# A change to a kernel

A Trainium2 kernel in raw Bass. Each change is traced through the code before it is run; then its result is given, and at the end why.

## The inputs

The reference program's inputs, by name, type and shape:

~~~text
L0_attn_x: float32 [2, 2048, 256]
L0_attn_ln_gamma: float32 [256]
L0_attn_ln_beta: float32 [256]
L0_attn_W_in: float32 [1024, 256]
L0_attn_conv_w: float32 [512, 1, 4]
L0_attn_conv_b: float32 [512]
L0_attn_W_out: float32 [256, 512]
L0_attn_A: float32 [16, 16]
L0_attn_Bm: float32 [16, 512]
L0_attn_Cm: float32 [16, 512]
L0_ffn_Wq: float32 [256, 512]
L0_ffn_bq: float32 [512]
L0_ffn_bn_gamma: float32 [64]
L0_ffn_bn_beta: float32 [64]
L0_ffn_sub_key0: float32 [32, 32]
L0_ffn_sub_key1: float32 [32, 32]
L0_ffn_expert_down: float32 [256, 256]
L0_ffn_expert_up: float32 [256, 256]
L1_attn_Wq: float32 [256, 256]
L1_attn_bq: float32 [256]
L1_attn_Wk: float32 [256, 256]
L1_attn_bk: float32 [256]
L1_attn_Wv: float32 [256, 256]
L1_attn_bv: float32 [256]
L1_attn_Wo: float32 [256, 256]
L1_attn_bo: float32 [256]
L1_ffn_gate_w: float32 [8, 256]
L1_ffn_gate_b: float32 [8]
L1_ffn_w1: float32 [8, 256, 1024]
L1_ffn_b1: float32 [8, 1024]
L1_ffn_w2: float32 [8, 1024, 256]
L1_ffn_b2: float32 [8, 256]
~~~

## The kernel

This version passes the check below. Parts that the changes do not touch are left out, as marked.

~~~python
from contextlib import ExitStack
import numpy as np
import concourse.bass as bass
from concourse import mybir
F32 = mybir.dt.float32
BF16 = mybir.dt.bfloat16
I32 = mybir.dt.int32
U32 = mybir.dt.uint32
ALU = mybir.AluOpType
ACT = mybir.ActivationFunctionType
AX_X = mybir.AxisListType.X
P = 128
BATCH, SEQ, D = 2, 2048, 256
# ... lines 14 to 18 left out
DC = D // P
# ... lines 20 to 37 left out
EXPERTS, FF, CAP = 8, 1024, 640
CT = CAP // P
FC = FF // P
SLOTS = EXPERTS * CAP
PARTS_Q = (0, 0, 1, 1, 0, 2)
PARTS_K = (0, 1, 0, 1, 2, 0)
def program(nc, inp, out):
    ctx = ExitStack()
    with ctx:
        def sem(name):
            return ctx.enter_context(nc.semaphore(name))
        def keep(name, shape, dt=F32):
            return ctx.enter_context(nc.sbuf_tensor(name, shape, dt))
        res = keep("res", [P, TILES, D])
        ident = keep("ident", [P, P])
# ... lines 53 to 63 left out
        with ExitStack() as c0:
            normT = c0.enter_context(nc.sbuf_tensor("normT", [P, DC, TOK], F32))
            with ExitStack() as c1:
                ssmT = c1.enter_context(nc.sbuf_tensor("ssmT", [P, DC, TOK], F32))
                norm_first(nc, sem, inp, res, normT, ssmT, ident, identb, weights)
                ssm(nc, sem, res, normT, ssmT, weights, keys, moe_in)
            product_keys(nc, sem, res, normT, ident, weights, keys)
# ... lines 71 to 73 left out
        with ExitStack() as c2:
            logits = c2.enter_context(nc.sbuf_tensor("logits", [P, TILES, EXPERTS], F32))
            places = Places(nc, sem, inp, c2)
            norm_project(nc, sem, inp, res, rows, ident, rowsT, v_pad, logits, places)
            operands = Operands(nc, sem, ahead, rowsT, v_pad)
            route(nc, sem, logits, weight, gather_at, scatter_at, places, operands, identb)
        with ExitStack() as c3:
            wo = c3.enter_context(nc.sbuf_tensor("wo", [P, DC, D], F32))
            attention(nc, sem, inp, res, operands, rows, scatter_at, moe_in, wo, ident, identb)
# ... lines 83 to 85 left out
            attention_out(nc, sem, res, ctxt, wo, ident, experts)
        moe(nc, sem, inp, res, weight, gather_at, moe_out, ident, out, experts)
# ... lines 88 to 97 left out
class Weights:
    def __init__(self, nc, sem, stack, inp):
        def sb(name, shape):
            return stack.enter_context(nc.sbuf_tensor("w_" + name, shape, F32, side="right"))
# ... lines 102 to 142 left out
def norm_first(nc, sem, inp, res, normT, ssmT, ident, identb, weights):
    x = inp["x"].rearrange("b (t p) d -> p (b t) d", p=P)
    with ExitStack() as c:
        def sb(name, shape, dt=F32):
            return c.enter_context(nc.sbuf_tensor("n1_" + name, shape, dt))
# ... lines 148 to 161 left out
        with nc.Block() as block:
            @block.sync
            def _(sp):
                for h in range(2):
                    sp.dma_start(res[:, h * SUB:(h + 1) * SUB, :], x[:, h * SUB:(h + 1) * SUB, :]).then_inc(x_in[h], 16)
                for t, src in ((ident, inp["c_ident"]), (gb, inp["gb"])):
                    sp.dma_start(t[:], src).then_inc(const_in, 16)
                with sp.Fori(1, BLOCKS // 2) as jj:
# ... lines 170 to 175 left out
            def _(pool):
                weights.clear(nc.gpsimd)
                with pool.Fori(0, BLOCKS // 2) as jj:
# ... lines 179 to 184 left out
            def _(dve):
# ... lines 186 to 189 left out
                def statistics(j, h, jj):
# ... lines 191 to 194 left out
                    if not isinstance(j, int) or j > 0:
# ... lines 196 to 223 left out
                def two_blocks(jj, final):
                    for h in range(2):
                        j = jj * 2 + h
                        if not (final and h):
# ... lines 228 to 230 left out
                with dve.Fori(0, BLOCKS // 2 - 1) as jj:
# ... lines 232 to 234 left out
            def _(pe):
# ... lines 236 to 238 left out
                with pe.Fori(0, BLOCKS // 2) as jj:
                    for h in range(2):
# ... lines 241 to 243 left out
                        for d in range(DC):
                            for s in range(SUB):
                                last = nc.tensor.transpose(ps[:, h, d, s * P:(s + 1) * P], xn[:, h, s, d * P:(d + 1) * P], ident[:])
# ... lines 247 to 249 left out
                        for d in range(DC):
                            for s in range(SUB):
                                last = nc.tensor.transpose(ps[:, h, DC + d, s * P:(s + 1) * P], x2[:, h, s, d * P:(d + 1) * P], ident[:])
                        last.then_inc(turned2, 1)
            @block.scalar
            def _(act):
                act.wait_ge(const_in, 32)
                nc.scalar.activation(identb[:], ident[:], ACT.Copy)
# ... lines 258 to 260 left out
                def two_blocks(jj, final):
                    for h in range(2):
                        j = jj * 2 + h
                        if not (final and h):
# ... lines 265 to 272 left out
                with act.Fori(0, BLOCKS // 2 - 1) as jj:
                    two_blocks(jj, False)
                two_blocks(BLOCKS // 2 - 1, True)
class KeyStats:
    def __init__(self, nc, sem, stack):
        def sb(name, shape):
            return stack.enter_context(nc.sbuf_tensor("ks_" + name, shape, F32, side="right"))
# ... lines 280 to 345 left out
def ssm(nc, sem, res, normT, ssmT, weights, keys, moe_in):
    w_in, w_ine, w_out, bmT = weights.w_in, weights.w_ine, weights.w_out, weights.bmT
    cm, own, cw, pw, inner = weights.cm, weights.own, weights.cw, weights.pw, weights.inner
    with ExitStack() as c:
        def sb(name, shape, dt=F32):
            return c.enter_context(nc.sbuf_tensor("ss_" + name, shape, dt))
# ... lines 352 to 468 left out
        c_made, c_left, o_made, o_left = sem("mx_c_made"), sem("mx_c_left"), sem("mx_o_made"), sem("mx_o_left")
        own_ok = sem("mx_own_ok")
        halo_ok, conv_ok, gate_ok, silu_ok, y_ok = (sem("mx_" + n) for n in ("halo_ok", "conv_ok", "gate_ok", "silu_ok", "y_ok"))
        with nc.Block() as block:
            @block.tensor
            def _(pe):
# ... lines 475 to 487 left out
                def finish(j, more):
# ... lines 489 to 495 left out
                    for s in range(SUB):
                        pe.wait_ge(o_left, j * SUB + s + 1)
# ... lines 498 to 502 left out
                with pe.Fori(0, BLOCKS - 1) as j:
# ... lines 504 to 506 left out
            def _(act):
# ... lines 508 to 524 left out
                with act.Fori(0, BLOCKS) as j:
                    enter(j)
            @block.vector
            def _(dve):
                dve.nop().then_inc(o_made, 1)
                dve.nop().then_inc(c_left, 2)
                dve.nop().then_inc(o_left, 2)
# ... lines 532 to 548 left out
                def finish(j, more):
# ... lines 550 to 560 left out
                    for s in range(SUB):
                        dve.wait_ge(o_made, j * SUB + s + 2)
                        row = res[:, bass.ds(j * SUB + s, 1), :].rearrange("p a n -> p (a n)")
                        nc.vector.tensor_tensor(row, row, pC[:, s % 2, 0:D], ALU.add).then_inc(o_left, 1)
# ... lines 565 to 567 left out
                with dve.Fori(0, BLOCKS - 1) as j:
                    finish(j, True)
                finish(BLOCKS - 1, False)
def product_keys(nc, sem, res, normT, ident, weights, stats):
# ... lines 572 to 574 left out
    with ExitStack() as c:
        def sb(name, shape, dt=F32):
            return c.enter_context(nc.sbuf_tensor("pk_" + name, shape, dt))
# ... lines 578 to 587 left out
        both = sb("both", [P, 2, PK_HEADS])
# ... lines 589 to 598 left out
        pT = c.enter_context(nc.psum_tensor("pk_pT", [P, BLK], F32))
        pO = c.enter_context(nc.psum_tensor("pk_pO", [P, BLK], F32))
        turned = pT[:].rearrange("p (e t) -> p e t", e=DC)
        names = ("relay", "piece", "piece_out", "sq_ok", "n2_ok", "root_ok", "inv_ok", "sc_ok", "s_ok", "ex_ok", "search",
                 "a0_ok", "multiplied", "prod_ok", "summed", "wt_ok", "turn_ok", "gw_ok", "o_ok", "o_left")
        (relay, piece, piece_out, sq_ok, n2_ok, root_ok, inv_ok, sc_ok, s_ok, ex_ok, search,
         a0_ok, multiplied, prod_ok, summed, wt_ok, turn_ok, gw_ok, o_ok, o_left) = (sem("pk_" + n) for n in names)
        def rounds(engine, step):
            with engine.Fori(0, PAIRS // 4 - 1) as jj:
# ... lines 608 to 611 left out
        with nc.Block() as block:
            @block.tensor
            def _(pe):
# ... lines 615 to 618 left out
                pe.nop().then_inc(o_left, 1)
# ... lines 620 to 644 left out
                def step(n, b, i, final):
                    if i % 2 and not final:
                        norms(b + 2 + i // 2)
                    if i % 2 == 0 and not final:
                        pieces(b + 2 + i // 2, range(QCH))
                    if not (final and i >= 1):
# ... lines 651 to 653 left out
                    for t in range(2):
                        for e in range(DC):
                            last = nc.tensor.transpose(turned[:, e, t * P:(t + 1) * P], wt[:, t, e * P:(e + 1) * P], ident[:])
                    last.then_inc(turn_ok, 1)
                    pe.wait_ge(gw_ok, n + 2)
                    pe.wait_ge(o_left, n + 1)
# ... lines 660 to 664 left out
                    if i % 2 == 0 and not final:
# ... lines 666 to 677 left out
            def _(act):
                def queries(b, h):
                    if not isinstance(b, int) or b > 1:
# ... lines 681 to 686 left out
                    if not isinstance(b, int) or b > 0:
                        act.wait_ge(n2_ok, b)
                    nc.scalar.activation(qs[:], qn[:, h], ACT.Square).then_inc(sq_ok, 1)
                def roots(b, h):
                    act.wait_ge(n2_ok, b + 1)
                    if not isinstance(b, int) or b > 1:
                        act.wait_ge(inv_ok, b * 2 - 2)
                    nc.scalar.activation(nrm[:, h, :], pN[:, 0:SUB * SETS], ACT.Sqrt).then_inc(root_ok, 1)
                def gates(b, h):
                    if not isinstance(b, int) or b > 1:
# ... lines 697 to 700 left out
                def exps(k, slot):
                    act.wait_ge(s_ok, k + 2)
                    if not isinstance(k, int) or k > 1:
                        act.wait_ge(prod_ok, k * 2 - 2)
                    nc.scalar.activation(ex[:, slot], s_[:, slot], ACT.Exp).then_inc(ex_ok, 1)
                def step(n, b, i, final):
                    if i % 2 == 0 and not final:
                        queries(b + 2 + i // 2, i // 2)
                    if not (final and i >= 2):
                        exps(n + 2, i % 2)
                    if i % 2 and not final:
# ... lines 712 to 723 left out
            def _(pool):
                with pool.Fori(0, PAIRS // 2) as kk:
# ... lines 726 to 739 left out
            def _(dve):
# ... lines 741 to 750 left out
                def scale(k, b, h, slot):
                    dve.wait_ge(sc_ok, k + 1)
                    dve.wait_ge(inv_ok, b * 2 + 2)
                    if not isinstance(k, int) or k > 1:
# ... lines 755 to 820 left out
                def leave(n, b, h, p):
# ... lines 822 to 824 left out
                    nc.vector.tensor_tensor(gw[:], g[:, h, :, p * 2 * P:(p + 1) * 2 * P], turned, ALU.mult).then_inc(gw_ok, 1)
                def onto_res(n):
                    dve.wait_ge(o_ok, n + 2)
                    rows = res[:, bass.ds(n * 2, 2), :]
                    nc.vector.tensor_tensor(rows, rows, pO[:].rearrange("p (t d) -> p t d", t=2), ALU.add).then_inc(o_left, 1)
                def step(n, b, i, final):
                    after = not (final and i == 3)
                    if after:
                        pair = Search(n + 1, (i + 1) % 2)
                        pair.best()
                    if not (final and i >= 2):
# ... lines 836 to 840 left out
                    if after:
                        pair.only_four()
                    add_heads(n, 0)
                    if after:
                        pair.mark()
                        pair.mask()
                    add_heads(n, 1)
                    add_last(n)
                    if after:
                        pair.sums()
                    leave(n, b + i // 2, i // 2, i % 2)
                    if after:
                        pair.shares()
                        pair.rest()
# ... lines 855 to 858 left out
                pair = Search(0, 0)
                pair.best()
                scale(1, 0, 0, 1)
                for stage in (pair.only_four, pair.mark, pair.mask, pair.sums, pair.shares, pair.rest):
                    stage()
                rounds(dve, step)
def norm_project(nc, sem, inp, res, rows, ident, rowsT, v_pad, logits, places):
    with ExitStack() as c:
        def sb(name, shape, dt=F32):
            return c.enter_context(nc.sbuf_tensor("pj_" + name, shape, dt))
# ... lines 869 to 873 left out
        xT = sb("xT", [P, 2, DC, BLK])
        w = [sb("w" + n, [P, DC, D]) for n in "qk"]
        wv = sb("wv", [P, DC, D + EXPERTS])
        b = [sb("b" + n, [P, 2]) for n in "qk"]
        bv = sb("bv", [P, D])
        gate_b = sb("gate_b", [P, EXPERTS])
        cos = sb("cos", [P, BATCH, SEQ])
        sin = sb("sin", [P, BATCH, SEQ])
        turn = sb("turn", [P, 4, BLK])
# ... lines 883 to 886 left out
        pT = c.enter_context(nc.psum_tensor("pj_pT", [P, DC, BLK], F32))
        pE = c.enter_context(nc.psum_tensor("pj_pE", [P, 4, BLK], F32))
        pV = c.enter_context(nc.psum_tensor("pj_pV", [P, 2, BLK], F32))
        (w_ok, stat, var_ok, std_ok, xn_ok, turned, kept, x_ok, p_ok, p_left, v_ok, v_left, rot, r_ok, part0, part1,
         part2, rest1, padded, store_free, relay) = (sem("pj_" + n) for n in (
             "w_ok", "stat", "var_ok", "std_ok", "xn_ok", "turned", "kept", "x_ok", "p_ok", "p_left", "v_ok", "v_left",
# ... lines 893 to 898 left out
        loads = [(w[0][:], inp["Wq"]), (w[1][:], inp["Wk"]), (wv[:, :, 0:D], inp["Wv"]), (wv[:, :, D:], inp["gate"]),
                 (b[0][:], inp["bq"]), (b[1][:], inp["bk"]), (bv[:], inp["bv"].broadcast_to((P, D))),
                 (gate_b[:], inp["gate_b"].broadcast_to((P, EXPERTS)))]
        assert BATCH == 2 and BLOCKS == 8
        W_ALL = 16 * len(loads)
        with nc.Block() as block:
            @block.sync
            def _(sp):
# ... lines 907 to 916 left out
                with sp.Fori(0, BATCH) as bt:
                    with sp.Fori(0, PB // 2) as ii:
# ... lines 919 to 937 left out
            def _(pool):
# ... lines 939 to 944 left out
                with pool.Fori(0, BLOCKS // 2) as jj:
# ... lines 946 to 954 left out
            def _(act):
# ... lines 956 to 964 left out
                def turn(n, h):
                    act.wait_ge(turned, n + 2)
                    if not isinstance(n, int) or n > 1:
                        act.wait_ge(v_ok, (n - 1) * SUB + 1)
                    nc.scalar.activation(xT[:, h], pT[:], ACT.Copy).then_inc(x_ok, 1)
# ... lines 970 to 975 left out
                def two_blocks(jj, final):
                    for h in range(2):
                        j = jj * 2 + h
                        more = not (final and h)
                        if more:
                            keep(j + 1)
                            turn(j + 1, 1 - h)
# ... lines 983 to 987 left out
                        if not final:
# ... lines 989 to 991 left out
                turn(0, 0)
                root(1)
                with act.Fori(0, BLOCKS // 2 - 1) as jj:
# ... lines 995 to 997 left out
            def _(pe):
                pe.nop().then_inc(x_ok, 1)
                def transposes(n):
                    pe.wait_ge(xn_ok, n * SUB + SUB)
                    pe.wait_ge(x_ok, n + 1)
                    for d in range(DC):
                        for s in range(SUB):
                            last = nc.tensor.transpose(pT[:, d, s * P:(s + 1) * P], xn[:, s, d * P:(d + 1) * P], ident[:])
                    last.then_inc(turned, 1)
                def two_blocks(jj, final):
                    for h in range(2):
                        j = jj * 2 + h
                        pe.wait_ge(x_ok, j + 2)
                        for qk in range(2):
                            pe.wait_ge(p_left, j * 2 + qk + 1)
                            for eo in range(2):
                                for d in range(DC):
                                    last = nc.tensor.matmul(pE[:, qk * 2 + eo, :], w[qk][:, d, eo * P:(eo + 1) * P], xT[:, h, d, :],
                                                            start=d == 0, stop=d == DC - 1)
                            last.then_inc(p_ok, 1)
                            if qk == 0 and not (final and h):
                                transposes(j + 1)
                        for s in range(SUB):
                            pe.wait_ge(v_left, (j * SUB + s) * 2 + 1)
                            for d in range(DC):
                                last = nc.tensor.matmul(pV[:, s % 2, 0:D + EXPERTS], xT[:, h, d, s * P:(s + 1) * P], wv[:, d, :],
# ... lines 1024 to 1027 left out
                with pe.Fori(0, BLOCKS // 2 - 1) as jj:
# ... lines 1029 to 1031 left out
            def _(dve):
                dve.nop().then_inc(turned, 1)
# ... lines 1034 to 1038 left out
                def variance(n):
                    if not isinstance(n, int) or n > 0:
# ... lines 1041 to 1050 left out
                def normalise(n):
# ... lines 1052 to 1054 left out
                    dve.wait_ge(turned, n + 1)
# ... lines 1056 to 1060 left out
                def rotate(j, qk):
# ... lines 1062 to 1065 left out
                    for k, (eo, table) in enumerate(((0, cos), (0, sin), (1, sin), (1, cos))):
                        nc.vector.scalar_tensor_tensor(turn[:, k, :], pE[:, qk * 2 + eo, :], b[qk][:, eo:eo + 1],
# ... lines 1068 to 1071 left out
                    nc.vector.tensor_tensor(r[:, qk], turn[:, 0:2, :], turn[:, 2:4, :], ALU.subtract).then_inc(r_ok, 1)
                def two_blocks(jj, final):
                    dve.wait_ge(tables, jj + 1)
                    for h in range(2):
                        j = jj * 2 + h
                        if not (final and h):
# ... lines 1078 to 1081 left out
                        for s in range(SUB):
# ... lines 1083 to 1086 left out
                            nc.vector.tensor_tensor(lg, pV[:, s % 2, D:D + EXPERTS], gate_b[:], ALU.add).then_inc(v_left, 1)
                        if not final:
# ... lines 1089 to 1094 left out
                with dve.Fori(0, BLOCKS // 2 - 1) as jj:
                    two_blocks(jj, False)
                two_blocks(BLOCKS // 2 - 1, True)
class Operands:
    def __init__(self, nc, sem, stack, rowsT, v_pad):
        def sb(name, shape, dt):
            return stack.enter_context(nc.sbuf_tensor("op_" + name, shape, dt, side="right"))
# ... lines 1102 to 1114 left out
class Places:
    def __init__(self, nc, sem, inp, stack):
        def sb(name, shape):
            return stack.enter_context(nc.sbuf_tensor("pl_" + name, shape, F32))
        self.inp = inp
        self.before = sb("before", [P, P])
        self.ones = sb("ones", [P, P])
        self.expert = sb("expert", [P, EXPERTS])
# ... lines 1123 to 1128 left out
def route(nc, sem, logits, weight, gather_at, scatter_at, places, operands, identb):
    TE = TILES * EXPERTS
    with ExitStack() as c:
        def sb(name, shape, dt=F32):
            return c.enter_context(nc.sbuf_tensor("rt_" + name, shape, dt))
        before, ones, expert, trash, w_ok = places.before, places.ones, places.expert, places.trash, places.ok
        e = sb("e", [P, TILES, EXPERTS])
        hot = sb("hot", [P, TILES, EXPERTS])
        cand = sb("cand", [P, TILES, EXPERTS])
        sums = sb("sums", [P, 2, TILES, EXPERTS])
        at = sb("at", [P, TILES, EXPERTS])
# ... lines 1140 to 1143 left out
        with nc.Block() as block:
# ... lines 1145 to 1165 left out
            def _(dve):
# ... lines 1167 to 1169 left out
                def by_token(k):
                    return v[:, k, :].unsqueeze(2).broadcast_to((P, TILES, EXPERTS))
                per_expert = expert[:].unsqueeze(1).broadcast_to((P, TILES, EXPERTS))
# ... lines 1173 to 1176 left out
                then(nc.vector.tensor_scalar(cand[:], hot[:], -float(EXPERTS), None, ALU.mult))
# ... lines 1178 to 1180 left out
                then(nc.vector.tensor_scalar(v[:, IDX, :], v[:, IDX, :], float(EXPERTS), None, ALU.add))
# ... lines 1182 to 1186 left out
                then(nc.vector.tensor_copy(sums[:, 0, 1:, :], pc[:, 1, 0:TE].rearrange("p (t e) -> p t e", e=EXPERTS)[:, :TILES - 1]))
# ... lines 1188 to 1192 left out
                then(nc.vector.tensor_tensor(at[:], sums[:, cur], pc[:, 0, 0:TE].rearrange("p (t e) -> p t e", e=EXPERTS), ALU.add))
# ... lines 1194 to 1210 left out
def attention_timeline():
# ... lines 1212 to 1214 left out
    ready, turn = [], None
    for s in range(2):
# ... lines 1217 to 1223 left out
        for n in mine:
# ... lines 1225 to 1230 left out
            for pair in range(2):
                events.append(("S", n + 1, pair))
# ... lines 1233 to 1238 left out
            if turn is not None:
                events.append(("T", turn))
                turn = None
            events.append(("V", n))
            if n + 1 == len(steps) or steps[n + 1][:2] != steps[n][:2]:
                turn = 4 * s + steps[n][1]
                events.append(("O", turn))
# ... lines 1246 to 1252 left out
    events.append(("T", turn))
# ... lines 1254 to 1256 left out
def attention(nc, sem, inp, res, operands, rows, scatter_at, moe_in, wo, ident, identb):
# ... lines 1258 to 1272 left out
    with ExitStack() as c:
        def sb(name, shape, dt=F32):
            return c.enter_context(nc.sbuf_tensor("at_" + name, shape, dt))
# ... lines 1276 to 1291 left out
        names = ("w_ok", "masks_ok", "m_made", "m_left", "neg_ok", "row_made", "row_ok", "row_in",
                 "s_made", "p_ok", "pv", "o_ok", "turned", "inv_ok", "ctx_ok", "relay", "clean", "sent")
        (w_ok, masks_ok, m_made, m_left, neg_ok, row_made, row_ok, row_in,
         s_made, p_ok, pv, o_ok, turned, inv_ok, ctx_ok, relay, clean, sent) = (sem("at_" + n) for n in names)
        g_in, G_IN = operands.g_in, operands.per_group
        with nc.Block() as block:
            @block.sync
            def _(sp):
# ... lines 1300 to 1303 left out
                with sp.Fori(1, ROUNDS) as rnd:
# ... lines 1305 to 1308 left out
            def _(pool):
# ... lines 1310 to 1320 left out
                with pool.Fori(0, ROUNDS - 1) as rnd:
# ... lines 1322 to 1330 left out
            def _(pe):
# ... lines 1332 to 1358 left out
                def scores(rnd, step, pair):
                    s, qt, kt = STEPS[step % len(STEPS)]
                    n = rnd * len(STEPS) + step
                    if kt == 0 and pair == 0:
# ... lines 1363 to 1366 left out
                    pe.wait_ge(p_ok, n * 2 + pair + 1)
                    for x in range(2):
                        h = pair * 2 + x
                        last = nc.tensor.matmul(pS[:, pair, x, r * P:], k[0:ROWS, s, h, kt * P:(kt + 1) * P],
                                                q[0:ROWS, s, h, qt * BLK + r * P:(qt + 1) * BLK], start=True, stop=not diag)
                        if diag:
                            last = nc.tensor.matmul(pS[:, pair, x, r * P:(r + 1) * P], identb[:], mask_q, start=False, stop=True)
# ... lines 1374 to 1386 left out
                def turn_out(n, rows):
# ... lines 1388 to 1390 left out
                    for qs in range(SUB):
                        last = nc.tensor.transpose(pR[:, qs * P:(qs + 1) * P], o[:, qs * P:(qs + 1) * P], ident[:])
                    last.then_inc(turned, 1)
# ... lines 1394 to 1398 left out
                for pair in range(2):
                    scores(0, 0, pair)
                def one_round(rnd, final):
                    first = rnd * ITEMS
                    rows, turns, slot1 = AHEAD, 0, False
                    for e in EVENTS:
                        if final and last_round(e):
# ... lines 1406 to 1422 left out
                with pe.Fori(0, ROUNDS - 1) as rnd:
# ... lines 1424 to 1426 left out
            def _(act):
# ... lines 1428 to 1431 left out
                def exps(rnd, step, pair):
# ... lines 1433 to 1435 left out
                    act.wait_ge(s_made, n * 2 + pair + 1)
                    if pair == 0:
                        act.wait_ge(pv, n + 1)
                    nc.scalar.activation(prob[:, step % RING, pair * 2:pair * 2 + 2, r * P:], pS[:, pair, :, r * P:],
                                         ACT.Exp, scale=HD ** -0.5).then_inc(p_ok, 1)
                def row_copy(n):
                    act.wait_ge(row_made, n + 1)
                    if not isinstance(n, int) or n > 0:
# ... lines 1444 to 1447 left out
                for pair in range(2):
                    exps(0, 0, pair)
                def one_round(rnd, final):
                    for e in EVENTS:
                        if final and last_round(e):
# ... lines 1453 to 1457 left out
                        elif e[0] == "O":
# ... lines 1459 to 1461 left out
                            act.wait_ge(turned, n + 1)
                            nc.scalar.activation(o[:], pO[:], ACT.Copy).then_inc(o_ok, 1)
                with act.Fori(0, ROUNDS - 1) as rnd:
# ... lines 1465 to 1467 left out
            def _(dve):
                nc.vector.memset(pR[:], 0.0).then_inc(clean, 1)
                dve.nop().then_inc(neg_ok, 1)
                dve.nop().then_inc(turned, 1)
# ... lines 1472 to 1479 left out
                def negate(rnd, it):
                    dve.wait_ge(m_left, unit_number(rnd, it, UNITS[it % QT] - 1) + 3)
                    if not isinstance(rnd, int) or rnd > 0 or it > 1:
                        dve.wait_ge(row_made, rnd * ITEMS + it - 1)
                    nc.vector.tensor_reduce(neg[:, it % 2], peak[:, :, :, 0:it % QT + 1], AX_X, ALU.max, negate=True).then_inc(neg_ok, 1)
                def outputs(rnd, it):
                    n, s, qt = rnd * ITEMS + it, it // QT, it % QT
                    dve.wait_ge(turned, n + 2)
# ... lines 1488 to 1499 left out
                def one_round(rnd, final):
                    for e in EVENTS:
                        if final and last_round(e):
# ... lines 1503 to 1509 left out
                with dve.Fori(0, ROUNDS - 1) as rnd:
                    one_round(rnd, False)
                one_round(ROUNDS - 1, True)
class Experts:
    def __init__(self, nc, sem, inp, stack, moe_in):
        def sb(name, shape):
            return stack.enter_context(nc.sbuf_tensor("ex_" + name, shape, F32, side="right"))
        self.inp, self.moe_in = inp, moe_in
        self.w1 = [sb(f"w1_{s}", [P, DC, FF]) for s in range(2)]
        self.w2 = [sb(f"w2_{s}", [P, FC, D]) for s in range(2)]
        self.xe = [sb(f"xe_{s}", [P, CT, D]) for s in range(2)]
        self.b1 = sb("b1", [P, EXPERTS, FC])
        self.b2 = sb("b2", [P, EXPERTS, D])
        self.e_in = [sem(f"ex_e_in{s}") for s in range(2)]
        self.b_ok = sem("ex_b_ok")
    def load_biases(self, sp):
        sp.dma_start(self.b1[:], self.inp["b1"]).then_inc(self.b_ok, 16)
        sp.dma_start(self.b2[:].rearrange("p e d -> p (e d)"), self.inp["b2"].broadcast_to((P, EXPERTS * D))).then_inc(self.b_ok, 16)
    def load(self, sp, e, s):
        rows = self.moe_in[bass.ds(e * CAP, CAP), :].rearrange("(t p) d -> p t d", p=P)
        sp.dma_start(self.xe[s][:], rows).then_inc(self.e_in[s], 16)
        for w, name in ((self.w1, "w1"), (self.w2, "w2")):
            sp.dma_start(w[s][:], self.inp[name][:, bass.ds(e, 1), :, :].rearrange("p a c f -> p (a c) f")).then_inc(self.e_in[s], 16)
def attention_out(nc, sem, res, ctxt, wo, ident, experts):
    with ExitStack() as c:
        cx = [c.enter_context(nc.sbuf_tensor(f"ao_cx{h}", [P, SUB, D], F32)) for h in range(2)]
        cT = [c.enter_context(nc.sbuf_tensor(f"ao_cT{h}", [P, DC, BLK], F32)) for h in range(2)]
        pC = c.enter_context(nc.psum_tensor("ao_pC", [P, 2, DC, BLK], F32))
        pW = c.enter_context(nc.psum_tensor("ao_pW", [P, 2, BLK], F32))
        got, turned, cT_ok, made, left = (sem("ao_" + n) for n in ("got", "turned", "cT_ok", "made", "left"))
        with nc.Block() as block:
            @block.sync
            def _(sp):
                experts.load_biases(sp)
                for s in range(2):
                    experts.load(sp, s, s)
            @block.gpsimd
            def _(pool):
                pool.nop().then_inc(turned, 2)
                with pool.Fori(0, BATCH) as b:
                    with pool.Fori(0, QT // 2) as ii:
                        for h in range(2):
                            i = ii * 2 + h
                            pool.wait_ge(turned, b * QT + i + 1)
                            nc.gpsimd.tensor_copy(cx[h][:].rearrange("p s (g c) -> p g s c", g=HG),
                                                  ctxt[:, bass.ds(b * HG, HG), bass.ds(i * SUB, SUB), :]).then_inc(got, 1)
            @block.tensor
            def _(pe):
                pe.nop().then_inc(cT_ok, 2)
                def turn(j, h):
                    pe.wait_ge(got, j + 1)
                    pe.wait_ge(cT_ok, j + 1)
                    for d in range(DC):
                        for s in range(SUB):
                            last = nc.tensor.transpose(pC[:, h, d, s * P:(s + 1) * P], cx[h][:, s, d * P:(d + 1) * P], ident[:])
                    last.then_inc(turned, 1)
                def two_blocks(jj, final):
                    for h in range(2):
                        j = jj * 2 + h
                        if not (final and h):
                            turn(j + 1, 1 - h)
                        pe.wait_ge(cT_ok, j + 3)
                        for s in range(SUB):
                            pe.wait_ge(left, j * SUB + s + 1)
                            for d in range(DC):
                                last = nc.tensor.matmul(pW[:, s % 2, 0:D], cT[h][:, d, s * P:(s + 1) * P], wo[:, d, :],
                                                        start=d == 0, stop=d == DC - 1)
                            last.then_inc(made, 1)
                turn(0, 0)
                with pe.Fori(0, BLOCKS // 2 - 1) as jj:
                    two_blocks(jj, False)
                two_blocks(BLOCKS // 2 - 1, True)
            @block.scalar
            def _(act):
                act.nop().then_inc(made, SUB + 1)
                with act.Fori(0, BLOCKS // 2) as jj:
                    for h in range(2):
                        j = jj * 2 + h
                        act.wait_ge(turned, j + 3)
                        act.wait_ge(made, j * SUB + 1)
                        nc.scalar.activation(cT[h][:], pC[:, h], ACT.Copy).then_inc(cT_ok, 1)
            @block.vector
            def _(dve):
                dve.nop().then_inc(left, 2)
                with dve.Fori(0, BLOCKS) as j:
                    for s in range(SUB):
                        dve.wait_ge(made, j * SUB + s + SUB + 2)
                        row = res[:, bass.ds(j * SUB + s, 1), :].rearrange("p a n -> p (a n)")
                        nc.vector.tensor_tensor(row, row, pW[:, s % 2, 0:D], ALU.add).then_inc(left, 1)
def moe(nc, sem, inp, res, weight, gather_at, moe_out, ident, out, experts):
    HC = CT * P // 2
    with ExitStack() as c:
        def sb(name, shape, dt=F32):
            return c.enter_context(nc.sbuf_tensor("me_" + name, shape, dt))
# ... lines 1604 to 1610 stand in the diff
        pX = c.enter_context(nc.psum_tensor("me_pX", [P, 2, BLK], F32))
        pH = c.enter_context(nc.psum_tensor("me_pH", [P, 4, BLK], F32))
        pO = c.enter_context(nc.psum_tensor("me_pO", [P, 2, BLK], F32))
        stored, b1_ok, relay = sem("me_rows_stored"), sem("me_b1_ok"), sem("me_relay")
        e_out = [sem(f"me_e_out{s}") for s in range(2)]
        x_turn, x_left, h_made, h_left, o_made, o_left = (
            sem("me_" + n) for n in ("x_turn", "x_left", "h_made", "h_left", "o_made", "o_left"))
        with nc.Block() as block:
            @block.sync
            def _(sp):
                sp.nop().then_inc(o_made, 1)
                with sp.Fori(1, EXPERTS // 2) as pair:
                    for s in range(2):
                        sp.wait_ge(o_made, (pair * 2 + s - 1) * CT + 1)
# ... lines 1625 to 1639 stand in the diff
                                n = f * 2 + k
# ... lines 1641 to 1655 stand in the diff
                act.wait_ge(b_ok, 32)
                with act.Fori(0, EXPERTS) as e:
                    act.wait_ge(o_made, e * CT + 1)
                    act.wait_ge(h_left, e * FC * 2 + 4)
                    act.nop().then_inc(relay, 1)
                    nc.scalar.activation(b1e[:], b1[:, bass.ds(e, 1), :].rearrange("p a b -> p (a b)"), ACT.Copy).then_inc(b1_ok, 1)
                    act.wait_ge(b1_ok, e + 1)
                    for n in range(FC * 2):
                        act.wait_ge(h_made, e * FC * 2 + n + 2)
                        nc.scalar.activation(h[:, n // 2, (n % 2) * HC:(n % 2 + 1) * HC], pH[:, n % 4, 0:HC], ACT.Relu,
                                             bias=b1e[:, n // 2:n // 2 + 1]).then_inc(h_left, 1)
            @block.vector
            def _(dve):
                dve.nop().then_inc(h_made, 1)
                dve.nop().then_inc(stored, 2)
# ... lines 1671 to 1689 stand in the diff
                    for s in range(2):
                        e = pair * 2 + s
                        pool.wait_ge(o_left, (e + 1) * CT + 2)
                        pool.dma_start(moe_out[bass.ds(e * CAP, CAP), :].rearrange("(t p) d -> p t d", p=P), eo[s][:]).then_inc(e_out[s], 16)
                        pool.wait_ge(e_out[s], (pair + 1) * 16)
                        pool.nop().then_inc(stored, 1)
        got = [sem(f"me_got{j}") for j in range(BLOCKS)]
        done, stored = sem("me_done"), sem("me_stored")
        rows_out = out.rearrange("b (t p) d -> p (b t) d", p=P)
        y2 = [y[:, :, s, :] for s in range(2)]
        with nc.Block() as block:
            @block.gpsimd
            def _(pool):
                for j in range(BLOCKS):
                    if j >= 2:
                        pool.wait_ge(done, (j - 1) * SUB)
                    for t in range(SUB):
                        at = j * SUB + t
                        pool.indirect_dma_start(y2[j % 2][:, t, :], None, moe_out,
                                                bass.IndirectOffsetOnAxis(ap=gather_at[:, at:at + 1], axis=0)).then_inc(got[j], 16)
            @block.vector
            def _(dve):
                for j in range(BLOCKS):
                    dve.wait_ge(got[j], 16 * SUB)
                    for t in range(SUB):
                        at = j * SUB + t
                        nc.vector.scalar_tensor_tensor(res[:, at, :], y2[j % 2][:, t, :], weight[:, at:at + 1], res[:, at, :],
                                                       ALU.mult, ALU.add).then_inc(done, 1)
            @block.sync
            def _(sp):
                for j in range(BLOCKS):
                    sp.wait_ge(done, (j + 1) * SUB)
                    sp.dma_start(rows_out[:, j * SUB:(j + 1) * SUB, :], res[:, j * SUB:(j + 1) * SUB, :]).then_inc(stored, 16)
                sp.wait_ge(stored, 16 * BLOCKS)
def rows_on_partitions(w, chunks):
    return w.reshape(chunks, P, -1).transpose(1, 0, 2)
def arrays_for(i):
    a = {"x": i["L0_attn_x"]}
    ar = np.arange(P)
    a["c_ident"] = np.eye(P, dtype=np.float32)
    a["gb"] = np.stack([i["L0_attn_ln_gamma"].reshape(DC, P).T, i["L0_attn_ln_beta"].reshape(DC, P).T], 1)
    w_in = i["L0_attn_W_in"]
    a["W_inT"] = rows_on_partitions(w_in.T, DC)
    a["W_inE"] = rows_on_partitions(w_in[:INNER], IC)
    a["W_outT"] = rows_on_partitions(i["L0_attn_W_out"].T, IC)
    a["A"], a["A_T"] = i["L0_attn_A"], i["L0_attn_A"].T
    a["BmT"] = rows_on_partitions(i["L0_attn_Bm"].T, IC)
    a["Cm"] = i["L0_attn_Cm"]
    a["c_own"] = (ar[:, None] // STATE == np.arange(GROUPS)[None]).astype(np.float32)
    starts = np.arange(BLOCKS + 1) % (SEQ // BLK) == 0
    a["c_inner"] = np.tile(1.0 - starts.astype(np.float32), (P, 1))
    a["conv"] = rows_on_partitions(np.concatenate([i["L0_attn_conv_w"][:, 0], i["L0_attn_conv_b"][:, None]], 1), IC)
    a["Wq0"] = rows_on_partitions(i["L0_ffn_Wq"], DC)
    chan = np.stack([np.tile(i["L0_ffn_" + n], 2) for n in ("bn_gamma", "bn_beta")], 1)
    a["pk_vec"] = np.concatenate([i["L0_ffn_bq"].reshape(QCH, P).T, chan], 1)
    a["key0T"], a["key1T"] = i["L0_ffn_sub_key0"].T, i["L0_ffn_sub_key1"].T
    a["downT"] = rows_on_partitions(i["L0_ffn_expert_down"].T, DC)
    a["up"] = rows_on_partitions(i["L0_ffn_expert_up"], DC)
    a["c_heads"] = (ar[:, None] % QD == ar[None] % QD).astype(np.float32) / PK_HEADS
    a["c_halves"] = (ar[:, None] // HALF == np.arange(P // HALF)[None]).astype(np.float32)
    even_odd = np.concatenate([np.arange(0, D, 2), np.arange(1, D, 2)])
    for n in "qk":
        a["W" + n] = rows_on_partitions(i["L1_attn_W" + n][:, even_odd], DC)
        a["b" + n] = i["L1_attn_b" + n][even_odd].reshape(2, P).T
    a["Wv"], a["Wo"] = (rows_on_partitions(i["L1_attn_W" + n], DC) for n in "vo")
    a["bv"], a["bo"] = i["L1_attn_bv"][None], i["L1_attn_bo"][None]
    freq = np.power(10000.0, -2.0 * np.arange(P) / D).astype(np.float32)
    angle = (freq[:, None] * np.arange(SEQ, dtype=np.float32)[None]).astype(np.float64)
    a["c_cos"], a["c_sin"] = np.cos(angle).astype(np.float32), np.sin(angle).astype(np.float32)
    later = np.where(ar[None] > ar[:, None], -1e30, 0.0).astype(np.float32)
    a["c_masks"] = np.stack([later, later.T], 1)
    a["gate"] = rows_on_partitions(i["L1_ffn_gate_w"].T, DC)
    a["gate_b"] = i["L1_ffn_gate_b"][None]
    a["w1"] = i["L1_ffn_w1"].reshape(EXPERTS, DC, P, FF).transpose(2, 0, 1, 3)
    a["b1"] = i["L1_ffn_b1"].reshape(EXPERTS, FC, P).transpose(2, 0, 1)
    a["w2"] = i["L1_ffn_w2"].reshape(EXPERTS, FC, P, D).transpose(2, 0, 1, 3)
    a["b2"] = i["L1_ffn_b2"].reshape(1, EXPERTS * D)
    a["c_before"] = (ar[:, None] <= ar[None]).astype(np.float32)
    a["c_ones"] = np.ones((P, P), np.float32)
    a["c_trash"] = (SLOTS + ar[:, None] + P * np.arange(TILES)[None]).astype(np.float32)
    a["c_expert"] = np.tile(np.arange(EXPERTS, dtype=np.float32), (P, 1))
# ... lines 1771 to 1782 left out
~~~

## The check

Each version is built for the chip and then run in the instruction-level simulator with its race detector on. The run must end, and the outputs must be finite and agree with the reference within bounds. A version can fail by a data race, a semaphore race, a deadlock, NaN or inf, wrong values, a read of memory that it has not written, or a refusal by the build. The simulator fills memory that was never written with NaN and refuses most reads of bytes that still belong to an earlier tile. The race detector takes semaphore waits and drains, with what follows from them, as order. Queue order serves between TensorE's matmuls and transposes, except in the row-tile case below; on another engine it does not order a compute instruction's write after an earlier compute instruction's read, whatever the distance. It also counts as data races, when nothing orders them, two engines on one PSUM bank and 32-partition quadrant, reads included; two matmuls from different row tiles of one tiling mode into one bank and quadrant; and two Pool instructions in which different Q7 cores both read or both write the same 16 partitions, the cores being counted from each operand's start partition. A wait on an engine's compute instruction covers its earlier compute instructions. Most reads of SBUF or PSUM bytes last written under another tensor's name are refused, padding included.

## Change 1, to the kernel above

~~~diff
--- before.py
+++ after.py
@@ -1604,7 +1604,7 @@
         w1, w2, xe, b1, b2 = experts.w1, experts.w2, experts.xe, experts.b1, experts.b2
         b_ok, e_in = experts.b_ok, experts.e_in
         b1e = sb("b1e", [P, FC])
-        xT = sb("xT", [P, DC, CT * P])
+        xT = [sb(f"xT_{s}", [P, DC, CT * P]) for s in range(2)]
         h = sb("h", [P, FC, CT * P])
         eo = [sb(f"eo_{s}", [P, CT, D]) for s in range(2)]
         y = sb("y", [P, SUB, 2, D])
@@ -1625,15 +1625,16 @@
                         experts.load(sp, pair * 2 + s, s)
             @block.tensor
             def _(pe):
-                with pe.Fori(0, EXPERTS // 2) as pair:
+                def turn(e, s, pair):
+                    pe.wait_ge(e_in[s], pair * 48 + 48)
+                    for t in range(CT):
+                        pe.wait_ge(x_left, e * CT + t + 1)
+                        for d in range(DC):
+                            last = nc.tensor.transpose(pX[:, t % 2, d * P:(d + 1) * P], xe[s][:, t, d * P:(d + 1) * P], ident[:])
+                        last.then_inc(x_turn, 1)
+                def two_experts(pair, final):
                     for s in range(2):
                         e = pair * 2 + s
-                        pe.wait_ge(e_in[s], pair * 48 + 48)
-                        for t in range(CT):
-                            pe.wait_ge(x_left, e * CT + t + 1)
-                            for d in range(DC):
-                                last = nc.tensor.transpose(pX[:, t % 2, d * P:(d + 1) * P], xe[s][:, t, d * P:(d + 1) * P], ident[:])
-                            last.then_inc(x_turn, 1)
                         pe.wait_ge(x_left, e * CT + CT + 2)
                         for f in range(FC):
                             for k in range(2):
@@ -1641,15 +1642,21 @@
                                 pe.wait_ge(h_left, e * FC * 2 + n + 1)
                                 for d in range(DC):
                                     last = nc.tensor.matmul(pH[:, n % 4, 0:HC], w1[s][:, d, f * P:(f + 1) * P],
-                                                            xT[:, d, k * HC:(k + 1) * HC], start=d == 0, stop=d == DC - 1)
+                                                            xT[s][:, d, k * HC:(k + 1) * HC], start=d == 0, stop=d == DC - 1)
                                 last.then_inc(h_made, 1)
+                        if not (final and s):
+                            turn(e + 1, 1 - s, pair + s)
                         pe.wait_ge(h_left, (e + 1) * FC * 2 + 4)
                         for t in range(CT):
-                            pe.wait_ge(o_left, e * CT + t + 1)
+                            pe.wait_ge(o_left, e * CT + max(t, 1) + 1)
                             for f in range(FC):
                                 last = nc.tensor.matmul(pO[:, t % 2, 0:D], h[:, f, t * P:(t + 1) * P], w2[s][:, f, :],
                                                         start=f == 0, stop=f == FC - 1)
                             last.then_inc(o_made, 1)
+                turn(0, 0, 0)
+                with pe.Fori(0, EXPERTS // 2 - 1) as pair:
+                    two_experts(pair, False)
+                two_experts(EXPERTS // 2 - 1, True)
             @block.scalar
             def _(act):
                 act.nop().then_inc(h_left, 4)
@@ -1671,19 +1678,27 @@
                 dve.nop().then_inc(x_left, 2)
                 dve.nop().then_inc(o_left, 2)
                 dve.wait_ge(b_ok, 32)
-                with dve.Fori(0, EXPERTS // 2) as pair:
+                def turned(e, s):
+                    if not isinstance(e, int) or e > 1:
+                        dve.wait_ge(h_made, (e - 1) * FC * 2 + 1)
+                    for t in range(CT):
+                        dve.wait_ge(x_turn, e * CT + t + 1)
+                        nc.vector.tensor_copy(xT[s][:, :, t * P:(t + 1) * P],
+                                              pX[:, t % 2, 0:D].rearrange("p (c n) -> p c n", c=DC)).then_inc(x_left, 1)
+                def two_experts(pair, final):
                     for s in range(2):
                         e = pair * 2 + s
-                        dve.wait_ge(h_made, e * FC * 2 + 1)
-                        for t in range(CT):
-                            dve.wait_ge(x_turn, e * CT + t + 1)
-                            nc.vector.tensor_copy(xT[:, :, t * P:(t + 1) * P],
-                                                  pX[:, t % 2, 0:D].rearrange("p (c n) -> p c n", c=DC)).then_inc(x_left, 1)
+                        if not (final and s):
+                            turned(e + 1, 1 - s)
                         dve.wait_ge(stored, e + 1)
                         for t in range(CT):
                             dve.wait_ge(o_made, e * CT + t + 2)
                             nc.vector.tensor_tensor(eo[s][:, t, :], pO[:, t % 2, 0:D],
                                                     b2[:, bass.ds(e, 1), :].rearrange("p a d -> p (a d)"), ALU.add).then_inc(o_left, 1)
+                turned(0, 0)
+                with dve.Fori(0, EXPERTS // 2 - 1) as pair:
+                    two_experts(pair, False)
+                two_experts(EXPERTS // 2 - 1, True)
             @block.gpsimd
             def _(pool):
                 with pool.Fori(0, EXPERTS // 2) as pair:
~~~

### Trace

1. The diff by hunk.
 - `xT` becomes two SBUF tensors, `xT_0` and `xT_1`, each [128, 2, 640] F32.
 - PE: the transposes move into `turn(e, s, pair)`, which touches `e_in`, `x_left`, `pX`, `xe` and `x_turn`.
 - PE: the first matmul reads `xT[s]`. `turn(e + 1, 1 - s, pair + s)` now stands between the first matmuls and the second ones.
 - PE: the `o_left` wait becomes `e * CT + max(t, 1) + 1`. There is a prologue `turn(0, 0, 0)`, a loop of 3 pairs and a final pair.
 - DVE: the copies move into `turned(e, s)`, with wait `(e - 1) * FC * 2 + 1` on `h_made`. `turned(e + 1, 1 - s)` runs before the `eo` additions of e, with the same prologue, loop and final pair.

2. Constants and start values. CT = 5, FC = 8, FC * 2 = 16, DC = 2, HC = 320. Start values are `x_left` 2, `o_left` 2, `h_made` 1, `stored` 2 (all by DVE nops), `h_left` 4 (ACT), `o_made` 1 (SP) and `x_turn` 0. BLOCKS is 8 over 4096 tokens, so BLK = 512 and each last dimension of BLK in PSUM is one 2 KiB bank. `pX` 2, `pH` 4 and `pO` 2 make 8 banks, unchanged.

3. Space. Growth is 2 * 640 * 4 = 5120 bytes per partition. Known tenants are `res` 32 KiB, experts about 50 KiB, `h` 20, both `xT` 10, `eo` 10, `y` 8 and `ident` 0.5, about 131 KiB against about 208 usable. The tenants declared in lines 53 to 63 are left out, but the margin is wide.

4. Is `pX` safe for the PE? In `turn(0)`, t = 0 and 1 wait for `x_left` 1 and 2, met by the nop; t = 2 waits for 3, the copy of t = 0 out of the same bank. For expert 1, t = 0 goes to bank 0, last used by t = 4 of expert 0, and its own wait is 1 * 5 + 1 = 6, which covers only four copies. Does that leave the t = 4 copy racing? Earlier on the PE queue stands `pe.wait_ge(x_left, e * CT + CT + 2)` = 7 for e = 0, which is all five copies. The same holds for e = 3: 22 = 2 + 20, before `turn(4)`. Then t = 1 waits 5 * (e+1) + 2, again all of e, and t = 2 waits for one new copy. The bank question is answered by the wait in front of the first matmuls.

5. Is `xT[s]` overwritten while read? Expert 2 goes to slot 0, read by the matmuls of expert 0. `turned(2)` waits `h_made` >= 17 = 1 + 16, all matmuls of expert 0. Expert 5 waits 65, all of experts 0 to 3, and slot 1 was last read by expert 3. Expert 7 (integer, final) waits 97, covering 0 to 5. Experts 0 and 1 have no earlier reader; inside the loop e + 1 = 1 waits for 1, which the DVE's own nop supplied. The WAW between DVE copies of e and e + 2 goes through the same matmuls, which had waited for the old copies.

6. Is `xT[s]` written before it is read? Five copies of 128 columns over both chunks fill 640 columns under the right name, since `turned(e + 1, 1 - s)` and the reader of the next trip agree on the slot. The first matmul waits 5e + 7, the fifth copy of e. PE matmuls and transposes take SBUF operands and write PSUM, and the DVE copy reads PSUM and writes SBUF in F32; all are legal.

7. The loads. `turn(e + 1, 1 - s, pair + s)`: pair 0, s 0 gives `e_in[1]` >= 48; pair 0, s 1 gives `e_in[0]` >= 96; pair 2, s 1 gives `e_in[0]` >= 192; final s 0 gives `e_in[1]` >= 192. Each load adds 3 * 16 = 48, one in `attention_out` and three in the SP loop, so 192 exists in both. The load of expert 2 waits `o_made` >= 6, all second matmuls of expert 0; by then `xe[0]`, `w1[0]` and `w2[0]` are finished with on the PE, which completes matmuls in program order as the Trainium skill's tensor engine page states. The load of expert 3 waits 11, behind `turn(1)`. The wait for 48 stands before the matmuls that feed `o_made`, so the next round's increments cannot meet it.

8. `pO`. The removed position of the copies had carried order: DVE used to finish `eo` of e - 1 before copying expert e, so the old `o_left` wait of 5e + 1 at t = 0 was enough. Now `turned(e)` precedes those additions. Can t = 0 of expert 1 write bank 0 while t = 4 of expert 0 is still being read there? The new wait is 5 + 1 + 1 = 7 = 2 + 5, all additions of expert 0. At t = 1 it is 7 again; t = 2 waits 8, the addition of t = 0. For e = 0, t = 0 the value 2 comes from the nop. `max(t, 1)` supplies the lost order.

9. `h` and `pH`. ACT overwrites `h` for expert e after `o_made` >= 5e + 1, all second matmuls of e - 1. PE reads it after `h_left` >= 16(e + 1) + 4. Bank n % 4 is rewritten after 16e + n + 1, which is 4 plus n - 3 relus, hence n - 4 among them. None of this depended on the moved DVE code.

10. Deadlock.
 - PE order: turn 0, M1(0), turn 1, M2(0), M1(1), turn 2, M2(1).
 - DVE order: copies 0, copies 1, add 0, copies 2, add 1.
 - Copies 1 need turn 1, which follows M1(0) and itself waits only for copies and the load.
 - M2(0) t = 2 needs add 0 t = 0, behind copies 1, whose transposes stand before M2(0).
 - Copies 2 need `h_made` 17 and turn 2; turn 2 follows M1(1), which needs copies 1 and ACT, and ACT needs M2(0), whose last additions precede copies 2.
 - Turn 2 needs the load gated on `o_made` 6, already passed.
 - Last trip: no turn and no copies for e = 7, with PE and DVE skipping on the same condition.
 No cycle appears.

11. Semaphore races. `h_made` receives the DVE nop and PE increments; PE's first comes after `x_left` >= 7, which follows that nop. `o_made` receives the SP nop and PE increments; PE's first needs `h_left` >= 20, behind ACT's wait for `o_made` >= 1. `x_left`, `o_left` and `x_turn` each have one incrementing engine. `stored` gets the DVE nop and then Pool, which acts after `o_left` >= 7. Nothing unordered is left.

12. `eo[s]`: the wait `stored` >= e + 1 is 2 plus e - 1 stores, so e - 2 has left. The integer e in the final pair is accepted by `bass.ds` as in the printed `finish(BLOCKS - 1, False)`. No `turn` or `turned` name collides in the lines of `moe` shown.

13. Weighing: no fault was found. The riskiest new access is the PE write of `pO` bank 0 at t = 0 of each later expert, beside the DVE's last addition; `pe.wait_ge(o_left, e * CT + max(t, 1) + 1)` closes it. Next comes transpose 0 of expert e + 1 into `pX`, closed by the wait of 5e + 7. The forecast is a pass.

Verdict before the run: it passes the check (chance of passing: 95 in 100).

### Result

The version passed the check.

## Why change 1 passed

A near version failed with a data race:

~~~text
PsumBankConflict: PSUM bank conflict (core 0): PE WRITE(me_pO) and the earlier DVE READ(me_pO) both use PSUM bank 6, partitions 0-31, and nothing orders them: the earlier instruction is DVE instruction #3649 and engine PE is only synchronized with DVE instructions through #3648.
Prior Instruction I-15514 : DVE TensorTensor wait:S[me_o_made]>=36 out=[dt.float32@me_eo_0_set+1024:[[1280, 128], [1, 256]]] in=[dt.float32@me_pO_set:[[1024, 128], [1, 256]], dt.float32@ex_b2_set+1536:[[2048, 128], [1, 256]]] op=AluOpType.add  update:S[me_o_left]++1
[cut]
~~~

From that version to this one:

~~~diff
--- before.py
+++ after.py
@@ -1649,5 +1649,5 @@
                         pe.wait_ge(h_left, (e + 1) * FC * 2 + 4)
                         for t in range(CT):
-                            pe.wait_ge(o_left, e * CT + t + 1)
+                            pe.wait_ge(o_left, e * CT + max(t, 1) + 1)
                             for f in range(FC):
                                 last = nc.tensor.matmul(pO[:, t % 2, 0:D], h[:, f, t * P:(t + 1) * P], w2[s][:, f, :],
~~~

The weak place is `pO` bank 0 when the second matmuls of expert 7 begin. Fifth additions read bank 0, because t = 4 gives `t % 2` = 0, and t = 0 of the next expert writes it.

Before the change, the DVE finished the additions of e - 1 before copying expert e, so waiting for the copies also covered them. Now `turned(e + 1, 1 - s)` stands before the additions of e.

For experts 1 to 6 other waits still cover the gap. `turn(e + 1, ...)` at t = 2 needs the first copy of expert e + 1, which the DVE issues after all additions of e - 1. `if not (final and s):` removes that turn for expert 7.

The near version then had only `e * CT + t + 1` = 36. That is 2 from the nop plus 34 additions, ending at expert 6, t = 3. The message agrees: the DVE read waits for `me_o_made` >= 36 = 6 * 5 + 4 + 2, has `b2` offset 1536 = 6 * 256, and PE is synchronized only one DVE instruction short. That the PE write is expert 7, t = 0 is likely, since the message does not name it. `max(t, 1)` makes the wait 37, all 35 additions.

The deciding rule, from the check and the skill's PSUM page, is that two engines on one bank and quadrant need an order. The page calls the collision a hardware error.

The trace in hindsight. The forecast was right. Step 8 decided it: it named the bank, the late fifth addition and the `max(t, 1)` line.

Step 8 is false in "supplies the lost order" for its example, expert 1. There `turn(2, ...)` at t = 2 already waits for `x_left` 13 = 2 + 11, the first copy of expert 2, which follows all additions of expert 0. Step 13 repeats this with "at t = 0 of each later expert"; without `max`, only expert 7 is exposed.

The result settles for this checker the doubts on space, deadlock, semaphore races and the integer e in the final pair. Step 3 rested partly on left-out declarations, where it relied on a wide margin. No chip run is shown.

To carry over. When software pipelining moves one engine's copies ahead of its PSUM reads, recount each wait that leaned on the old order, above all in the peeled last trip, where the next item's waits are skipped.
